# A change to a kernel

A Trainium2 kernel in raw Bass. Each change is traced through the code before it is run; then its result is given, and at the end why.

## The inputs

From the reference program:

~~~python
kernel_name = 'mk_flamingo_gated_d1_seqx_r2_793fd1'
~~~

The reference program's inputs, by name, type and shape:

~~~text
x: float32 [4, 1024, 1024]
ctx_1024: float32 [4, 1024, 512]
g_xattn: float32 [1]
g_ffn: float32 [1]
L0_xattn_in_proj_w: float32 [1024, 512]
L0_xattn_conv_w: float32 [1024, 4]
L0_xattn_conv_b: float32 [1024]
L0_xattn_x_proj_w: float32 [64, 1024]
L0_xattn_dt_proj_w: float32 [1024, 32]
L0_xattn_dt_proj_b: float32 [1024]
L0_xattn_A_log: float32 [1024, 16]
L0_xattn_D: float32 [1024]
L0_ffn_gate_w: float32 [32, 1024]
L0_ffn_gate_bias: float32 [32]
L0_ffn_w1: float32 [32, 1024, 512]
L0_ffn_w2: float32 [32, 512, 1024]
L0_ffn_w3: float32 [32, 1024, 512]
L0_ffn_shared_gate: float32 [1024, 1024]
L0_ffn_shared_up: float32 [1024, 1024]
L0_ffn_shared_down: float32 [1024, 1024]
~~~

## The kernel

This version passes the check below. Parts that the changes do not touch are left out, as marked.

~~~python
from contextlib import ExitStack
import concourse.bass as bass
from concourse import mybir
P = 128
B, L, DM = 4, 1024, 512
DI, NST, DR, DC = 1024, 16, 32, 4
H, F, FS = 1024, 512, 1024
NE, TOPK, NG, TG = 32, 4, 4, 2
CAP = 2 * (2 * 512 * TOPK // NE)
NT = B * L
SCALE, EPS = 2.0, 1e-5
ET = DI // P
KD = DM // P
KH = H // P
# ... lines 15 to 17 left out
HB = 512
NEWTON = 3
# ... lines 20 to 23 left out
TB = 32
NC = L // TB
# ... lines 26 to 33 left out
def after(eng, sem, value):
    if isinstance(value, int):
        if value > 0:
            eng.wait_ge(sem, value)
    else:
        assert value.min_val > 0
        eng.wait_ge(sem, value)
# ... lines 41 to 57 left out
class Steps:
    def __init__(self, eng, sem, per):
        self.eng, self.sem, self.per, self.n, self.turn = eng, sem, per, 0, 0
    def start(self, turn):
        self.turn, self.n = turn, 0
# ... lines 63 to 66 left out
    def then(self, ins, gate=None):
# ... lines 68 to 70 left out
        if gate is not None:
            self.eng.sem_inc(gate, 1)
def inverse_root(st, dve, y, var, tmp):
    st.then(dve.tensor_scalar(tmp[:, 0:1], var, EPS, None, ALU.add))
    st.then(dve.tensor_scalar(tmp[:, 1:2].bitcast(I32), tmp[:, 0:1].bitcast(I32), 1, None, ALU.arith_shift_right))
    st.then(dve.tensor_scalar(y.bitcast(I32), tmp[:, 1:2].bitcast(I32), -1.0, float(0x5F3759DF), ALU.mult, ALU.add))
    for _ in range(NEWTON):
        st.then(dve.scalar_tensor_tensor(out=tmp[:, 1:2], in0=y, scalar=y, in1=tmp[:, 0:1], op0=ALU.mult, op1=ALU.mult))
        st.then(dve.tensor_scalar(tmp[:, 1:2], tmp[:, 1:2], -0.5, 1.5, ALU.mult, ALU.add))
        st.then(dve.tensor_tensor(y, y, tmp[:, 1:2], ALU.mult))
def inverse_roots(st, dve, y, var, tmp):
    st.then(dve.tensor_scalar(tmp[:, 0, :], var, EPS, None, ALU.add))
    st.then(dve.tensor_scalar(tmp[:, 1, :].bitcast(I32), tmp[:, 0, :].bitcast(I32), 1, None, ALU.arith_shift_right))
    st.then(dve.tensor_scalar(y.bitcast(I32), tmp[:, 1, :].bitcast(I32), -1.0, float(0x5F3759DF), ALU.mult, ALU.add))
    for _ in range(NEWTON):
        st.then(dve.tensor_tensor(tmp[:, 1, :], y, y, ALU.mult))
        st.then(dve.tensor_tensor(tmp[:, 1, :], tmp[:, 1, :], tmp[:, 0, :], ALU.mult))
        st.then(dve.tensor_scalar(tmp[:, 1, :], tmp[:, 1, :], -0.5, 1.5, ALU.mult, ALU.add))
        st.then(dve.tensor_tensor(y, y, tmp[:, 1, :], ALU.mult))
def mamba_inputs(nc, io, dr):
# ... lines 91 to 101 stand in the diff
        a_neg = sb("a_neg", [P, ET, NST + 1])
        ident = sb("ident1", [P, P])
# ... lines 104 to 122 stand in the diff
        vT = psV[:].rearrange("p (t c) -> p t c", c=P)
        s_w = sem("p1_weights")
        s_first = sem("p1_first_operands")
        s_w2 = sem("p1_in_proj_rest")
        s_ctx = sem("p1_ctx_loaded")
        s_psx = sem("p1_in_projected")
        s_cv = sem("p1_conv_steps")
        s_conv = sem("p1_conv_done")
# ... lines 131 to 136 stand in the diff
        s_exp = sem("p1_exp_done")
        s_ln = sem("p1_ln_done")
        s_cs = sem("p1_correction_steps")
        s_cor = sem("p1_correction")
        s_lc = sem("p1_log1p")
        s_dl = sem("p1_delta")
        s_du = sem("p1_du")
        s_dutr = sem("p1_du_transposed")
        s_duhi = sem("p1_du_heads")
        s_dulo = sem("p1_du_rests")
        s_dust = [sem(f"p1_du_stored{i}") for i in range(2)]
        s_st = [sem(f"p1_delta_stored{i}") for i in range(SR)]
        s_ust = [sem(f"p1_u_stored{i}") for i in range(2 * ET)]
        s_xs = sem("p1_x_loaded_for_stats")
        s_bn = sem("p1_bn_stats")
        s_fence = sem("p1_dve_gate")
        s_mv = sem("p1_mean_and_variance")
        s_rt = sem("p1_root_steps")
        s_z = sem("p1_z_scales")
        s_xz = [sem(f"p1_xz_loaded{i}") for i in range(2)]
        s_sz = sem("p1_gate")
        s_sztr = sem("p1_gate_transposed")
        s_szev = sem("p1_gate_copied")
        s_szst = sem("p1_gate_stored")
        s_bttr = sem("p1_b_transposed")
        s_bthi = sem("p1_b_heads")
        s_btlo = sem("p1_b_rests")
        s_btst = sem("p1_b_stored")
        s_a = sem("p1_a")
        s_a2 = sem("p1_a2")
        s_ast = sem("p1_a_stored")
        block = ctx.enter_context(nc.Block())
        f32 = lambda ap: ap.bitcast(F32)
        def steps(body):
            for s in range(Q + DUT + 1):
                body(s)
        def on_tile(s, lag, do):
            if 0 <= s - lag < Q:
                do(s - lag)
        def passed(s, lag):
            return min(max(s - lag + 1, 0), Q)
        def batch_at(s, et):
            return s // ET - 1 if s % ET == et and 0 < s // ET <= B else None
        def u_at(q, start=0, size=L):
            return u[:, (q // ET) % 2, q % ET, start:start + size]
        def times_u(eng, q):
# ... lines 183 to 195 stand in the diff
                sp.dma_start(dst, src).then_inc(s_w, 16)
            sp.dma_start(ctxT[:, 0, :, HB:L], ctx_src[0][:, :, HB:L]).then_inc(s_ctx, 16)
            sp.dma_start(w_in[:, :, HB:DI], w_src[:, :, HB:DI]).then_inc(s_w2, 16)
            def x_tile(q):
                return io["x"][q // ET, (q % ET) * P:(q % ET + 1) * P, :]
            def load_stats(q):
                after(sp, s_bn, q)
                sp.dma_start(xs[:], x_tile(q)).then_inc(s_xs, 16)
            def load_z(q):
                after(sp, s_sztr, q - 1)
                sp.dma_start(xz[:, q % 2, :], x_tile(q)).then_inc(s_xz[q % 2], 16)
            def load_ctx(b):
                after(sp, s_psx, (b - 1) * ET)
                sp.dma_start(ctxT[:, b % 2], ctx_src[b]).then_inc(s_ctx, 16)
            def store_u(q):
                sp.wait_ge(s_u, q + 1)
                sp.dma_start(dr["u"][q], u_at(q)).then_inc(s_ust[q % (2 * ET)], 16)
            def store_c(b):
                sp.wait_ge(s_xd, b + 1)
                sp.dma_start(dr["c"][b], xd[DR + NST:DR + 2 * NST, :]).then_inc(s_cst, 16)
            def store_b(b):
                sp.wait_ge(s_bthi, b + 1)
                sp.wait_ge(s_btlo, b + 1)
                for c in range(4):
                    sp.dma_start(dr["bT"][b, c].rearrange("(t p) n -> p t n", p=P), f32(bT[:, c % 2])).then_inc(s_btst, 16)
            def store_delta(q):
                sp.wait_ge(s_dl, q + 1)
                sp.dma_start(dr["dl"][q], rbuf[:, q % SR, :]).then_inc(s_st[q % SR], 16)
            def store_gate(q):
                sp.wait_ge(s_szev, q + 1)
                sp.dma_start(dr["szT"][q], szT[:]).then_inc(s_szst, 16)
            def store_du(q):
                for part, ready in ((0, s_duhi), (1, s_dulo)):
                    sp.wait_ge(ready, q + 1)
                    sp.dma_start(dr["duT"][q, part].rearrange("(t p) e -> p t e", p=P), f32(duT[:, part]))\
                        .then_inc(s_dust[part], 16)
            def step(s):
                on_tile(s, 0, load_stats)
                on_tile(s, DUT, store_du)
                if s % ET == 1 and s // ET + 1 < B:
                    load_ctx(s // ET + 1)
                on_tile(s, XP, store_u)
                on_tile(s, LOG + 1, store_delta)
                b = batch_at(s, 3)
                if b is not None:
                    store_c(b)
                b = batch_at(s, 4)
                if b is not None:
                    store_b(b)
                on_tile(s, ZS - 1, load_z)
                on_tile(s, SZT, store_gate)
# ... lines 247 to 250 left out
            sp.wait_ge(s_cst, 16 * B)
            sp.wait_ge(s_btst, 64 * B)
            for s in s_ust:
                sp.wait_ge(s, 16 * B // 2)
            for s in s_st:
                sp.wait_ge(s, 16 * Q // SR)
            for s in (*s_dust, s_szst):
                sp.wait_ge(s, 16 * Q)
        @block.tensor
        def _(pe):
            pe.wait_ge(s_first, 32)
            def in_proj(q, hb):
                b, et = q // ET, q % ET
                if et == 0 and hb == 0 and b:
                    pe.wait_ge(s_ctx, b * 16 + 16)
                if q == 0 and hb == 1:
                    pe.wait_ge(s_ctx, 16)
                if q == HB // P and hb == 0:
                    pe.wait_ge(s_w2, 16)
                if hb == 0:
                    after(pe, s_conv, q - 1)
                for k in range(KD):
                    mm = pe.matmul(psX[q % 2][:, hb * HB:(hb + 1) * HB], w_in[:, k, et * P:(et + 1) * P],
                                   ctxT[:, b % 2, k, hb * HB:(hb + 1) * HB], start=(k == 0), stop=(k == KD - 1))
                if hb:
                    mm.then_inc(s_psx, 1)
# ... lines 277 to 294 stand in the diff
                mm.then_inc(s_xp, 1)
# ... lines 296 to 340 stand in the diff
                after(act, s_btst, b * 64)
                act.activation(bT[:, 0], vT[:, :, 0:NST], ACT.Copy).then_inc(s_bthi, 1)
            def u_silu(q):
# ... lines 344 to 351 stand in the diff
            def gate_copy(q):
                act.wait_ge(s_sztr, q + 1)
                after(act, s_szst, q * 16)
                act.activation(szT[:], vT, ACT.Copy).then_inc(s_szev, 1)
# ... lines 356 to 368 stand in the diff
                    for e in (q - 1, q):
                        act.activation(ebuf[:, e % SR, :], ebuf[:, e % SR, :], ACT.Exp, scale=-1.0).then_inc(s_exp, 1)
                    act.wait_ge(s_exp, q + 1)
                    after(act, s_dl, q - SR + 1)
                    for e in (q - 1, q):
                        act.activation(lbuf[:, e % SR, :], ebuf[:, e % SR, :], ACT.Ln, bias=1.0).then_inc(s_ln, 1)
            def step(s):
                on_tile(s, DUT, du_head)
                on_tile(s, USILU, u_silu)
                on_tile(s, ZS, z_silu)
                b = batch_at(s, 2)
# ... lines 380 to 389 stand in the diff
            cv = Steps(dve, s_cv, DC - 1)
            cs = Steps(dve, s_cs, 1)
            rt = Steps(dve, s_rt, 3 + 4 * NEWTON)
            def gate_stats(q):
                dve.wait_ge(s_xs, q * 16 + 16)
                after(dve, s_mv, q)
                dve.bn_stats(stats[:, 0:6], xs[:, 0:HB])
# ... lines 397 to 413 stand in the diff
                after(dve, s_ust[q % (2 * ET)], (q // (2 * ET)) * 16)
                after(dve, s_du, q - 2 * ET + 1)
                cv.start(q)
                cv.then(dve.tensor_scalar(u_at(q), px[:, :], conv_w[:, et, DC - 1:DC], conv_b[:, et:et + 1],
                                          ALU.mult, ALU.add))
                for k in range(1, DC):
                    ins = dve.scalar_tensor_tensor(out=u_at(q, k, L - k), in0=px[:, 0:L - k],
                                                   scalar=conv_w[:, et, DC - 1 - k:DC - k], in1=u_at(q, k, L - k),
                                                   op0=ALU.mult, op1=ALU.add)
                    if k < DC - 1:
                        cv.then(ins)
                    else:
                        ins.then_inc(s_conv, 1)
                cv.end()
            def correction(q):
                cs.start(q)
                dve.wait_ge(s_exp, q + 1)
                dve.wait_ge(s_ln, q + 1)
                after(dve, s_cor, q)
                cs.then(dve.tensor_scalar(cbuf[:], ebuf[:, q % SR, :], 1.0, 1.0, ALU.add, ALU.subtract))
                dve.tensor_tensor(ebuf[:, q % SR, :], ebuf[:, q % SR, :], cbuf[:], ALU.subtract).then_inc(s_cor, 1)
# ... lines 435 to 441 stand in the diff
                dve.tensor_tensor(bT[:, 1], vT[:, :, 0:NST], f32(bT[:, 0]), ALU.subtract).then_inc(s_btlo, 1)
# ... lines 443 to 457 stand in the diff
            steps(step)
        @block.gpsimd
        def _(pool):
            def delta(q):
                e = q % SR
                pool.wait_ge(s_ln, q + 1)
# ... lines 464 to 469 stand in the diff
            steps(lambda s: on_tile(s, LOG, delta))
def selective_scan(nc, io, dr):
    with ExitStack() as ctx:
        sb = lambda name, shape, dt=F32: ctx.enter_context(nc.sbuf_tensor(name, shape, dt))
        sem = Semaphores(nc, ctx)
        NU = B * ET
        SETS = NU * NST
        PARTS = 4
        CP = NC // PARTS
        HR = 3
        AHEAD, BEHIND = 3, 6
        GATED, ADDED, SKIPPED = 1, 3, 8
        ident = sb("ident2", [P, P])
        skip = sb("skip", [P, P])
        gate = sb("gate2", [P, 1])
        m = sb("m", [P, NST // GN, NC, TB, GN], F32R)
        duT = sb("du_taps", [P, NC, P], F32R)
        c = sb("c", [P, NST, L])
        ad = sb("ad", [P, 2, NST + 1])
        dl = sb("dl", [P, 2, L])
        dbu = sb("dbu", [P, 2, GN, L])
        h = sb("h", [P, HR, L])
        aux = sb("aux", [P, ET, P])
        xl = sb("xl", [P, ET, P])
        da = [ctx.enter_context(nc.psum_tensor(f"da{i}", [P, L], F32)) for i in range(2)]
        psb = ctx.enter_context(nc.psum_tensor("psb", [P, CP, TB, GN], F32))
        psy = ctx.enter_context(nc.psum_tensor("psy", [P, ET, P], F32))
# ... lines 497 to 525 left out
        def _(sp):
# ... lines 527 to 530 left out
            def load_du(i, r):
                after(sp, s_mm, (i - 1) * NST + NST - PARTS + r + 1 if i else 0)
                for k in range(4):
                    sp.dma_start(f32(duT[k * TB:(k + 1) * TB, r * CP:(r + 1) * CP, :]),
                                 dr["duT"][i, k // 2].rearrange("(k p) e -> p k e", p=TB)[:, r * CP:(r + 1) * CP, :])\
                        .then_inc(s_du[r], 16)
            def load_m(b, g):
# ... lines 538 to 541 left out
                src = dr["bT"][b].rearrange("k (c t) n -> k c t n", t=TB)
                for t in range(TB):
                    sp.dma_start(f32(m[t::TB, g, :, t, :]), src[:, :, t, g * GN:(g + 1) * GN]).then_inc(s_m[g], 16)
# ... lines 545 to 547 left out
            def tile_of(ap, b, et):
                return ap[b].rearrange("(t p) (e c) -> e p t c", p=P, c=P)[et]
# ... lines 550 to 555 left out
            def load_x(i):
                after(sp, s_xst, i * 16)
                sp.dma_start(xl[:], tile_of(io["x"], i // ET, i % ET)).then_inc(s_xl, 16)
# ... lines 559 to 576 left out
            for i in range(NU):
                b = i // ET + 1
                turn = i % ET == ET - 1 and b < B
# ... lines 580 to 608 left out
        def _(act):
            act.dma_start(gate[:], io["g_x"].partition_broadcast(P)).then_inc(s_c, 16)
            act.dma_start(ident[:], io["ident"]).then_inc(s_c, 16)
            act.wait_ge(s_c, 32)
            act.activation(gate[:], gate[:], ACT.Tanh).then_inc(s_gate, 1)
            def copy_input(k):
# ... lines 615 to 619 left out
                act.activation(dbu[:, g % 2, :, r * CP * TB:(r + 1) * CP * TB],
                               psb[:].rearrange("p c t n -> p n (c t)"), ACT.Copy).then_inc(s_ev, 1)
            def unit(i, n, k):
# ... lines 623 to 627 left out
                if n == 2:
                    after(act, s_skip, i)
                    act.activation(skip[:], ident[:], ACT.Copy, scale=ad[:, i % 2, NST:NST + 1]).then_inc(s_sk, 1)
# ... lines 631 to 634 left out
        def _(dve):
            for g in (0, 2):
                dve.memset(f32(m[:, g]), 0.0).then_inc(s_zero[g], 1)
            def gate_tile(i):
                dve.wait_ge(s_szl, i * 16 + 16)
                dve.wait_ge(s_ys, i * NST + NST)
                dve.scalar_tensor_tensor(out=aux[:], in0=psy[:], scalar=gate[:, 0:1], in1=aux[:],
                                         op0=ALU.mult, op1=ALU.mult).then_inc(s_gated, 1)
            def unit(i, n, k):
# ... lines 644 to 646 left out
                dve.tensor_tensor_scan(h[:, k % HR, :], da[k % 2][:, :], dbu[:, (k // GN) % 2, k % GN, :], 0.0, ALU.mult,
                                       ALU.add).then_inc(s_scan, 1)
# ... lines 649 to 654 left out
        def _(pool):
            for g in (1, 3):
                pool.memset(f32(m[:, g]), 0.0).then_inc(s_zero[g], 1)
            def add_x(i):
                pool.wait_ge(s_gated, i + 1)
                pool.wait_ge(s_xl, i * 16 + 16)
                pool.tensor_tensor(xl[:], xl[:], aux[:], ALU.add).then_inc(s_x1, 1)
            def unit(i, n, k):
# ... lines 663 to 665 left out
                pool.tensor_tensor(h[:, k % HR, :], h[:, k % HR, :], c[:, n, :], ALU.mult).then_inc(s_hc, 1)
# ... lines 667 to 671 left out
        def _(pe):
            pe.wait_ge(s_c, 32)
            def multiply_b(k):
# ... lines 675 to 680 left out
                for j in range(CP):
                    mm = pe.matmul(psb[:, j], duT[:, r * CP + j, :], m[:, g, r * CP + j], start=True, stop=True)
                mm.then_inc(s_mm, 1)
            def add_state(k):
# ... lines 685 to 688 left out
                for t in range(ET):
                    mm = pe.matmul(psy[:, t, :], h[:, k % HR, t * P:(t + 1) * P], ident[:], is_transpose=True,
                                   start=(n == 0 and t % 4 == 0), stop=(n == NST - 1 and t % 4 == 3))
                mm.then_inc(s_ys, 1)
                if n == SKIPPED:
                    pe.wait_ge(s_sk, i + 1)
                    pe.wait_ge(s_ut, i * 16 + 16)
                    for t in range(ET):
                        mm = pe.matmul(psy[:, t, :], ut[:, t * P:(t + 1) * P], skip[:], start=False, stop=False)
                    mm.then_inc(s_skip, 1)
# ... lines 699 to 703 left out
def shared_pass(nc, io, dr, part, slots, weights, out=None):
    route = part == 0
    with ExitStack() as ctx:
        nm = lambda name: f"{name}_s{part}"
        sb = lambda name, shape, dt=F32: ctx.enter_context(nc.sbuf_tensor(nm(name), shape, dt))
        ps = lambda name, shape: ctx.enter_context(nc.psum_tensor(nm(name), shape, F32))
        named = Semaphores(nc, ctx)
        sem = lambda name: named(nm(name))
        EG = NE // NG
        KF = HB // P
        WN = KH * HB
        raw = sb("raw", [P, 2, WN])
        wsp = sb("wsp", [P, 3, 2, WN], F32R)
        ident = sb("ident", [P, P])
# ... lines 718 to 721 left out
        sg = sb("sg", [P, HB])
        hT = sb("hT", [P, 2, KF, P], F32R)
        ac = sb("ac", [P, 2, H])
        psG, psU = ps("psG", [P, HB]), ps("psU", [P, HB])
        psO, psX, psH = ps("psO", [P, H]), ps("psXT", [P, 2, 4, P]), ps("psH", [P, KF, P])
        if route:
            psR = ps("psR", [P, HB])
# ... lines 729 to 732 left out
            bias = sb("bias", [P, NE])
# ... lines 734 to 739 left out
            stats, mv, root, rstd = sb("stats", [P, 12]), sb("mv", [P, 2]), sb("root", [P, 2]), sb("rstd", [P, 1])
# ... lines 741 to 755 left out
        NC = 8 if route else 2
# ... lines 757 to 783 left out
        if out is not None:
# ... lines 785 to 791 left out
        def _(sp):
            consts = [(gate[:], io["g_f"].partition_broadcast(P)), (ident[:], io["ident"])]
            if route:
                consts += [(tri[:], io["tri"]), (iota[:], io["iota"].partition_broadcast(P)),
                           (lower[:].rearrange("p a b -> p (a b)"), io["lower"].partition_broadcast(P)),
                           (bias[:], io["gate_b"].partition_broadcast(P)), (tok[:], io["tok"]),
                           (gw[:], io["gate_w"].rearrange("(k p) e -> p k e", p=P))]
            for dst, src in consts:
                sp.dma_start(dst, src).then_inc(s_c, 16)
# ... lines 801 to 806 left out
            cols = slice(part * HB, (part + 1) * HB)
            for m, src in enumerate((io["w_sg"][:, cols], io["w_su"][:, cols], io["w_sd"][cols, :])):
                blocks = (KF if m == 2 else KH) // 2
                for half in range(2):
                    if m == 2:
                        sp.wait_ge(s_wlo, half + 1)
                    sp.dma_start(raw[:, m % 2, halves[half]].rearrange("p (k f) -> p k f", k=blocks),
                                 src.rearrange("(h k p) f -> h p k f", h=2, p=P)[half]).then_inc(s_raw[m % 2][half], 16)
# ... lines 815 to 837 left out
        if route:
            @block.gpsimd
            def _(pool):
# ... lines 841 to 846 left out
                def pair(j):
                    for par in range(2):
                        t, first, early, last = split(j, par)
                        if not (isinstance(j, int) and j == 0):
                            pool.wait_ge(s_sct[par], j * 16 * TOPK)
                            pool.tensor_tensor(tok[:, par:par + 1], tok[:, par:par + 1], step[:], ALU.add).then_inc(s_tok, 1)
# ... lines 853 to 881 left out
        def _(pe):
# ... lines 883 to 885 left out
            def x_transpose(t, par, j):
# ... lines 887 to 891 left out
                for k in range(KH):
                    mm = pe.transpose(psX[:, k // 4, k % 4, :], xn[:, par, k * P:(k + 1) * P], ident[:])
                mm.then_inc(s_xtr, 1)
            def product(dst, lhs, rhs, done):
                for n, (l, r) in enumerate(zip(lhs, rhs)):
                    pe.matmul(dst, l[0], r[0], start=(n == 0), stop=False)
                    pe.matmul(dst, l[0], r[1], start=False, stop=False)
                    mm = pe.matmul(dst, l[1], r[0], start=False, stop=(n == len(lhs) - 1))
                if done is not None:
                    mm.then_inc(done, 1)
            def up(dst, m, par, done):
                product(dst[:], [[xT[:, par, c, k, :] for c in range(2)] for k in range(KH)],
                        [[wsp[:, m, c, k * HB:(k + 1) * HB] for c in range(2)] for k in range(KH)], done)
            def down(t):
                pe.wait_ge(s_hlo, t + 1)
                after(pe, s_ac if route else s_half, t)
                for hb in range(H // HB):
                    product(psO[:, hb * HB:(hb + 1) * HB], [[hT[:, c, k, :] for c in range(2)] for k in range(KF)],
                            [[wsp[:, 2, c, k * H + hb * HB:k * H + (hb + 1) * HB] for c in range(2)] for k in range(KF)],
                            s_d if hb else None)
            def pair(j):
                for par in range(2):
# ... lines 914 to 919 left out
                    if route:
                        after(pe, s_posr, t)
                        for k in range(KH):
                            mm = pe.matmul(psR[:, 0:NE], xTf[:, par, k, :], gw[:, k, :], start=(k == 0), stop=(k == KH - 1))
                        mm.then_inc(s_lg, 1)
# ... lines 925 to 942 left out
            def h_transpose(t):
                pe.wait_ge(s_h, t + 1)
                after(pe, s_hlo, t)
                for k in range(KF):
                    mm = pe.transpose(psH[:, k, :], sg[:, k * P:(k + 1) * P], ident[:])
                mm.then_inc(s_htr, 1)
# ... lines 949 to 953 left out
        def _(act):
            act.wait_ge(s_c, 16 * NC)
            act.activation(gate[:], gate[:], ACT.Tanh).then_inc(s_tanh, 1)
            def x_head(t, par):
                act.wait_ge(s_xtr, t + 1)
                after(act, s_u, t - 1)
                for hb in range(2):
                    ks = slice(4 * hb, 4 * hb + 4)
                    act.activation(xT[:, par, 0, ks, :], psX[:, hb], ACT.Copy).then_inc(s_xhi, 1)
                    if route:
                        act.activation(xTf[:, par, ks, :], psX[:, hb], ACT.Copy).then_inc(s_xhi, 1)
# ... lines 965 to 981 left out
            def h_head(t):
                act.wait_ge(s_htr, t + 1)
                after(act, s_d, t)
                act.activation(hT[:, 0], psH[:], ACT.Copy).then_inc(s_hhi, 1)
            def scaled_out(t, j, par):
                act.wait_ge(s_d, t + 1)
                after(act, s_acst[par], j * 16)
                act.activation(ac[:, par, :], psO[:], ACT.Copy, scale=gate[:, 0:1]).then_inc(s_ac, 1)
            x_head(0, 0)
            for m in range(3):
                for half in range(2):
                    act.wait_ge(s_raw[m % 2][half], 16 * (m // 2 + 1))
                    act.activation(wsp[:, m, 0, halves[half]], raw[:, m % 2, halves[half]], ACT.Copy).then_inc(s_whi, 1)
# ... lines 995 to 1002 left out
        def _(dve):
            f32 = lambda ap: ap.bitcast(F32)
            XH = 4 if route else 2
            def x_rest(t, par):
                for hb in range(2):
                    ks = slice(4 * hb, 4 * hb + 4)
                    dve.wait_ge(s_xhi, XH * t + XH // 2 * (hb + 1))
                    dve.tensor_tensor(xT[:, par, 1, ks, :], psX[:, hb], f32(xT[:, par, 0, ks, :]), ALU.subtract)\
                        .then_inc(s_xlo, 1)
            def h_rest(t):
                dve.wait_ge(s_hhi, t + 1)
                dve.tensor_tensor(hT[:, 1], psH[:], f32(hT[:, 0]), ALU.subtract).then_inc(s_hlo, 1)
            def multiply(t):
                dve.wait_ge(s_sg, t + 1)
                dve.wait_ge(s_u, t + 1)
                dve.tensor_tensor(sg[:], sg[:], psU[:], ALU.mult).then_inc(s_h, 1)
            def finish(t, j, par):
                dve.wait_ge(s_acl[par], j * 32 + 32)
                dve.wait_ge(s_y[par], j * 16 * TOPK + 16 * TOPK)
                for k in range(TOPK):
                    if k:
                        dve.wait_ge(s_sum, t * SUMS + k)
                    dve.scalar_tensor_tensor(out=ac[:, par, :], in0=y[:, par, k, :], scalar=weights[:, bass.ds(t * TOPK + k, 1)],
                                             in1=ac[:, par, :], op0=ALU.mult, op1=ALU.add).then_inc(s_sum, 1)
                dve.wait_ge(s_d, t + 1)
                dve.scalar_tensor_tensor(out=x1t[:, par, :], in0=psO[:], scalar=gate[:, 0:1], in1=x1t[:, par, :],
                                         op0=ALU.mult, op1=ALU.add).then_inc(s_half, 1)
                dve.wait_ge(s_half, t + 1)
                dve.wait_ge(s_sum, t * SUMS + TOPK)
                dve.tensor_tensor(ac[:, par, :], ac[:, par, :], x1t[:, par, :], ALU.add).then_inc(s_sum, 1)
# ... lines 1033 to 1037 left out
            def norm(t, j, par):
# ... lines 1039 to 1041 left out
                dve.bn_stats(stats[:, 0:6], xt[:, par, 0:HB])
                ln.then(dve.bn_stats(stats[:, 6:12], xt[:, par, HB:H]), s_fence)
                ln.then(dve.bn_aggr(mv[:], stats[:]))
                inverse_root(ln, dve, rstd[:], mv[:, 1:2], root)
                after(dve, s_xtr, t - 1)
                after(dve, s_xnst[par], j * 16)
                dve.tensor_scalar(xn[:, par, :], xt[:, par, :], mv[:, 0:1], rstd[:], ALU.subtract,
                                  ALU.mult).then_inc(s_xn, 1)
                ln.end()
            def choose(t):
# ... lines 1052 to 1054 left out
                st.then(dve.tensor_scalar(scores[:], th[:], 0.5, 0.5, ALU.mult, ALU.add))
                st.then(dve.tensor_tensor(scf, scores[:], bias[:], ALU.add), s_fence)
# ... lines 1057 to 1059 left out
                st.then(dve.tensor_tensor(gs[:], gm[:, :, 0], gm[:, :, 1], ALU.add))
# ... lines 1061 to 1064 left out
                st.then(dve.tensor_tensor(eq[:], eq[:], lower[:], ALU.mult))
                st.then(dve.tensor_tensor(gt[:], gt[:], eq[:], ALU.add))
                st.then(dve.tensor_reduce(rank[:], gt[:], AX, ALU.add))
                st.then(dve.tensor_scalar(rank[:], rank[:], float(TG), None, ALU.is_lt))
                st.then(dve.tensor_tensor(sc[:], sc[:], rank[:].unsqueeze(2).to_broadcast([P, NG, EG]), ALU.mult), s_fence)
# ... lines 1070 to 1075 left out
                dve.tensor_reduce(mask[:], oh[:].rearrange("p k e -> p e k"), AX, ALU.add).then_inc(s_mask, 1)
                st.then(dve.tensor_tensor(ow[:], oh[:], scores[:].unsqueeze(1).to_broadcast([P, TOPK, NE]), ALU.mult))
                st.then(dve.tensor_reduce(w4[:], ow[:], AX, ALU.add))
                st.then(dve.tensor_reduce(ws[:, 0:1], w4[:], AX, ALU.add))
                st.then(dve.tensor_scalar(ws[:, 0:1], ws[:, 0:1], 1e-20, None, ALU.add))
                st.then(dve.reciprocal(ws[:, 1:2], ws[:, 0:1]))
                st.then(dve.tensor_scalar(w4[:], w4[:], ws[:, 1:2], gate2[:, 0:1], ALU.mult, ALU.mult))
                assert st.n == CHOICE
            def queue(t, j, par):
                st.resume(t, CHOICE)
                dve.wait_ge(s_pos, t + 1)
                dve.tensor_tensor(ow[:], oh[:], psR[:, NE:2 * NE].unsqueeze(1).to_broadcast([P, TOPK, NE]),
                                  ALU.mult).then_inc(s_posr, 1)
                dve.wait_ge(s_mask, t + 1)
                dve.wait_ge(s_posr, t + 1)
                dve.tensor_tensor(run[:], run[:], mask[:], ALU.add).then_inc(s_run, 1)
                dve.wait_ge(s_run, t + 1)
                st.then(dve.tensor_reduce(pos[:], ow[:], AX, ALU.add))
                st.then(dve.tensor_scalar(over[:], pos[:], float(CAP), float(DROPPED), ALU.is_ge, ALU.mult))
                st.then(dve.scalar_tensor_tensor(out=sf[:], in0=idx[:], scalar=float(CAP), in1=pos[:], op0=ALU.mult,
                                                 op1=ALU.add))
                st.then(dve.tensor_tensor(sf[:], sf[:], over[:], ALU.add))
                after(dve, s_sct[par], j * 16 * TOPK)
                dve.tensor_copy(si[:, par, :], sf[:]).then_inc(s_slot, 1)
                dve.scalar_tensor_tensor(out=weights[:, bass.ds(t * TOPK, TOPK)], in0=pos[:], scalar=float(CAP), in1=w4[:],
                                         op0=ALU.is_lt, op1=ALU.mult)
# ... lines 1102 to 1119 left out
            if route:
                dve.wait_ge(s_init, 1)
                dve.tensor_scalar(gate2[:], gate[:], SCALE, None, ALU.mult)
                norm(0, 0, 0)
            x_rest(0, 0)
            for m in range(3):
                for half in range(2):
                    dve.wait_ge(s_whi, 2 * m + half + 1)
                    dve.tensor_tensor(wsp[:, m, 1, halves[half]], raw[:, m % 2, halves[half]],
                                      f32(wsp[:, m, 0, halves[half]]), ALU.subtract).then_inc(s_wlo, 1)
# ... lines 1130 to 1137 left out
def experts(nc, io, dr):
    with ExitStack() as ctx:
        sb = lambda name, shape, dt=F32: ctx.enter_context(nc.sbuf_tensor(name, shape, dt))
        ps = lambda name, shape: ctx.enter_context(nc.psum_tensor(name, shape, F32))
        sem = Semaphores(nc, ctx)
        KF = F // P
# ... lines 1144 to 1147 left out
        ident = sb("ident4", [P, P])
# ... lines 1149 to 1156 left out
        psO = [ps(f"psO4{t}", [P, HB]) for t in range(2)]
# ... lines 1158 to 1181 left out
        def rounds(e):
            last = isinstance(e, int) and e == NE - 1
            kept = [r for r in ROUNDS if r[0] == "h" or not last]
            return [(kind, t, hb, HEAD + e * NR + n, n % 2) for n, (kind, t, hb) in enumerate(kept)]
# ... lines 1186 to 1191 left out
        def _(sp):
# ... lines 1193 to 1195 left out
            def load_matrix(e, j, x, m):
                c = (3 * x + m) % 2
                after(sp, s_wlo, 3 * e + m - 1)
                src = (io["w1"], io["w3"], io["w2"])[m][e]
                sp.dma_start(raw[:, c, :].rearrange("p (k f) -> p k f", k=KF if m == 2 else KH),
                             src.rearrange("(k p) f -> p k f", p=P)).then_inc(s_raw[c], 16)
# ... lines 1202 to 1204 left out
            sp.dma_start(ident[:], io["ident"]).then_inc(s_c, 16)
# ... lines 1206 to 1250 left out
        def _(pe):
            pe.wait_ge(s_c, 16)
            def transpose_round(kind, t, hb, n, bank, e):
# ... lines 1254 to 1258 left out
                src = sg[:, t, :] if kind == "h" else xg[:, t, hb * HB:(hb + 1) * HB]
                for k in range(4):
                    mm = pe.transpose(psT[bank][:, k, :], src[:, k * P:(k + 1) * P], ident[:])
                mm.then_inc(s_tr, 1)
            def product(dst, lhs, rhs, done):
                for n, (l, r) in enumerate(zip(lhs, rhs)):
                    pe.matmul(dst, l[0], r[0], start=(n == 0), stop=False)
                    pe.matmul(dst, l[0], r[1], start=False, stop=False)
                    mm = pe.matmul(dst, l[1], r[0], start=False, stop=(n == len(lhs) - 1))
                mm.then_inc(done, 1)
            def weights_of(x, m, k, c0):
                slot = (3 * x + m) % WR
                width = H if m == 2 else F
                return [wsp[:, slot, part, k * width + c0:k * width + c0 + HB] for part in range(2)]
            def expert(e, j, x):
                for m, dst, done, read in ((0, psG, s_g, s_sg), (1, psU, s_u, s_h)):
                    pe.wait_ge(s_wlo, 3 * e + m + 1)
                    for t in range(TPE):
# ... lines 1277 to 1280 left out
                        product(dst[t][:], [[xT[:, t, part, k, :] for part in range(2)] for k in range(KH)],
                                [weights_of(x, m, k, 0) for k in range(KH)], done)
                for kind, t, hb, n, bank in rounds(e):
                    transpose_round(kind, t, hb, n, bank, e if kind == "h" else e + 1)
                pe.wait_ge(s_wlo, 3 * e + 3)
                rest = {(kind, t): n for kind, t, hb, n, bank in rounds(e)}
                for t in range(TPE):
                    pe.wait_ge(s_tlo, rest["h", t] + 1)
                    for hb in range(2):
                        after(pe, (s_oa, s_ob)[hb], TPE * e + t)
                        product(psO[hb][:], [[hT[:, t, part, k, :] for part in range(2)] for k in range(KF)],
                                [weights_of(x, 2, k, hb * HB) for k in range(KF)], s_d)
# ... lines 1293 to 1295 left out
        def splits(eng, e, step):
            for kind, t, hb, n, bank in rounds(e):
                dst = hT[:, t, :, :, :] if kind == "h" else xT[:, t, :, 4 * hb:4 * hb + 4, :]
                step(kind, t, n, bank, dst, e)
        @block.scalar
        def _(act):
            def head(kind, t, n, bank, dst, e):
# ... lines 1303 to 1305 left out
                elif e is not None:
                    act.wait_ge(s_u, TPE * e + TPE)
                act.activation(dst[:, 0], psT[bank][:], ACT.Copy).then_inc(s_thi, 1)
            def matrix_head(e, j, x, m):
# ... lines 1310 to 1315 left out
                act.activation(wsp[:, slot, 0, :], raw[:, c, :], ACT.Copy).then_inc(s_whi, 1)
            def out_half(e, t):
                act.wait_ge(s_d, 4 * e + 2 * t + 1)
                after(act, s_obst[t], e * 16)
                act.activation(ob[:, t, 0:HB], psO[0][:], ACT.Copy).then_inc(s_oa, 1)
# ... lines 1321 to 1344 left out
        def _(dve):
            def rest(kind, t, n, bank, dst, e):
                dve.wait_ge(s_thi, n + 1)
                dve.tensor_tensor(dst[:, 1], psT[bank][:], f32(dst[:, 0]), ALU.subtract).then_inc(s_tlo, 1)
            def matrix_rest(e, j, x, m):
                c, slot = (3 * x + m) % 2, (3 * x + m) % WR
                dve.wait_ge(s_whi, 3 * e + m + 1)
                dve.tensor_tensor(wsp[:, slot, 1, :], raw[:, c, :], f32(wsp[:, slot, 0, :]), ALU.subtract).then_inc(s_wlo, 1)
            def out_half(e, t):
                dve.wait_ge(s_d, 4 * e + 2 * t + 2)
                after(dve, s_obst[t], e * 16)
                dve.tensor_copy(ob[:, t, HB:H], psO[1][:]).then_inc(s_ob, 1)
            def expert(e, j, x):
# ... lines 1358 to 1362 left out
                for t in range(TPE):
                    dve.wait_ge(s_sg, TPE * e + t + 1)
                    dve.wait_ge(s_u, TPE * e + t + 1)
                    dve.tensor_tensor(sg[:, t, :], sg[:, t, :], psU[t][:], ALU.mult).then_inc(s_h, 1)
# ... lines 1367 to 1376 left out
def program(nc, io, out):
    assert FS == 2 * HB
    dt = lambda name, shape, t=F32: nc.dram_tensor(name, shape, t, kind="Internal").ap()
    dr = {k: dt("scratch_" + k, s) for k, s in dict(
        a=(ET, P, NST + 1), x1=(B, L, H), u=(B * ET, P, L), dl=(B * ET, P, L), szT=(B * ET, P, ET, P),
# ... lines 1382 to 1391 left out
def kernel(x, ctx_1024, g_xattn, g_ffn, L0_xattn_in_proj_w, L0_xattn_conv_w, L0_xattn_conv_b, L0_xattn_x_proj_w,
# ... lines 1393 to 1399 left out
    arrays = dict(
# ... lines 1401 to 1404 left out
        ident=np.eye(P, dtype=np.float32), tri=np.triu(np.ones((P, P), np.float32), 1),
# ... lines 1406 to 1410 left out
    io = {k: nc.dram_tensor("in_" + k, a.shape, mybir.dt.from_np(a.dtype), kind="ExternalInput").ap()
# ... lines 1412 to 1416 left out
~~~

## The check

Each version is built for the chip and then run in the instruction-level simulator with its race detector on. The run must end, and the outputs must be finite and agree with the reference within bounds. A version can fail by a data race, a semaphore race, a deadlock, NaN or inf, wrong values, a read of memory that it has not written, or a refusal by the build. The simulator fills memory that was never written with NaN and refuses most reads of bytes that still belong to an earlier tile. The race detector takes semaphore waits and drains, with what follows from them, as order. Queue order serves between TensorE's matmuls and transposes, except in the row-tile case below; on another engine it does not order a compute instruction's write after an earlier compute instruction's read, whatever the distance. It also counts as data races, when nothing orders them, two engines on one PSUM bank and 32-partition quadrant, reads included; two matmuls from different row tiles of one tiling mode into one bank and quadrant; and two Pool instructions in which different Q7 cores both read or both write the same 16 partitions, the cores being counted from each operand's start partition. A wait on an engine's compute instruction covers its earlier compute instructions. Most reads of SBUF or PSUM bytes last written under another tensor's name are refused, padding included.

## Change 1, to the kernel above

~~~diff
--- before.py
+++ after.py
@@ -91,11 +91,11 @@
     with ExitStack() as ctx:
         sb = lambda name, shape, dt=F32: ctx.enter_context(nc.sbuf_tensor(name, shape, dt))
         sem = Semaphores(nc, ctx)
-        Q, SR = B * ET, 4
-        USILU, XP, ZS, SZT, DT, LOG, DUT = 1, 2, ET, ET + 1, ET + 2, ET + 4, ET + 6
+        Q, SR, ZG = B * ET, 4, 4
+        USILU, XP, ZS, SZT, DT, LOG, DUT = 1, 2, ZG, ZG + 1, ET + 2, ET + 4, ET + 6
         w_in = sb("w_in", [P, KD, DI])
         w_x = sb("w_x", [P, ET, DR + 2 * NST])
-        w_dt = sb("w_dt", [DR, DI])
+        w_dts = sb("w_dt_split", [P, DI], F32R)
         conv_w = sb("conv_w", [P, ET, DC])
         conv_b = sb("conv_b", [P, ET])
         dt_b = sb("dt_b", [P, ET])
@@ -104,19 +104,21 @@
         ctxT = sb("ctxT", [P, 2, KD, L])
         u = sb("u", [P, 2, ET, L])
         xd = sb("xd", [DR + 2 * NST, L])
+        xds = sb("xd_split", [P, L], F32R)
         ebuf = sb("ebuf", [P, SR, L])
         rbuf = sb("rbuf", [P, SR, L])
         lbuf = sb("lbuf", [P, SR, L])
         cbuf = sb("cbuf", [P, L])
+        w_dt = cbuf[:, 0:DI]
         xs = sb("xs", [P, L])
         xz = sb("xz", [P, 2, L])
         szT = sb("szT", [P, ET, P])
         duT = sb("duT", [P, 2, ET, P], F32R)
         bT = sb("bT", [P, 2, ET, NST], F32R)
         stats = sb("stats", [P, 12])
-        mv = sb("mv", [P, ET, 2])
-        rstd = sb("rstd", [P, 2, 2, ET])
-        root = sb("root", [P, 2, ET])
+        mv = sb("mv", [P, ZG, 2])
+        rstd = sb("rstd", [P, 2, 2, ZG])
+        root = sb("root", [P, 2, ZG])
         psX = [ctx.enter_context(nc.psum_tensor(f"psX{i}", [P, L], F32)) for i in range(2)]
         psV = ctx.enter_context(nc.psum_tensor("psV", [P, L], F32))
         psD = ctx.enter_context(nc.psum_tensor("psD", [DR + 2 * NST, L], F32))
@@ -131,6 +133,11 @@
         s_u = sem("p1_u_ready")
         s_xp = sem("p1_xproj_done")
         s_xd = sem("p1_xd_ready")
+        s_xdhi = sem("p1_xd_heads")
+        s_xdlo = sem("p1_xd_rests")
+        s_wdhi = sem("p1_dt_weight_heads")
+        s_wdlo = sem("p1_dt_weight_rests")
+        s_relu = sem("p1_relu_done")
         s_cst = sem("p1_c_stored")
         s_dt = sem("p1_step_sizes")
         s_abs = sem("p1_abs_done")
@@ -183,13 +190,20 @@
             eng.wait_ge(s_dl, q + 1)
             eng.tensor_tensor(ebuf[:, q % SR, :], rbuf[:, q % SR, :], u_at(q), ALU.mult).then_inc(s_du, 1)
         tail = lambda q: q >= Q - LOG
+        late = lambda q: q >= Q - ET
+        def du_bank(q):
+            bank = psX[q % 2] if q + DUT >= Q else psV
+            return bank[:].rearrange("p (t c) -> p t c", c=P)
+        def b_before(s):
+            return min(max((s - 4) // ET, 0), B)
         @block.sync
         def _(sp):
             w_src = io["w_in"].rearrange("(k p) e -> p k e", p=P)
             ctx_src = io["ctxT"].rearrange("b (k p) l -> b p k l", p=P)
             sp.dma_start(w_in[:, :, 0:HB], w_src[:, :, 0:HB]).then_inc(s_first, 16)
             sp.dma_start(ctxT[:, 0, :, 0:HB], ctx_src[0][:, :, 0:HB]).then_inc(s_first, 16)
-            for dst, src in ((w_x[:], io["w_x"].rearrange("(t p) k -> p t k", p=P)), (w_dt[:], io["w_dt"]),
+            for dst, src in ((w_x[:], io["w_x"].rearrange("(t p) k -> p t k", p=P)),
+                             *((w_dt[k * DR:(k + 1) * DR], io["w_dt"]) for k in range(P // DR)),
                              (conv_w[:], io["conv_w"].rearrange("(t p) k -> p t k", p=P)),
                              (conv_b[:], io["conv_b"]), (dt_b[:], io["dt_b"]),
                              (a_neg[:], io["a_log_d"].rearrange("(t p) k -> p t k", p=P)), (ident[:], io["ident"])):
@@ -277,18 +291,24 @@
             def dt_proj(q):
                 et = q % ET
                 if et == 0:
-                    pe.wait_ge(s_xd, q // ET + 1)
-                after(pe, s_duhi, passed(q + DT, DUT))
-                after(pe, s_dulo, passed(q + DT, DUT))
+                    pe.wait_ge(s_xdhi, 2 * (q // ET + 1))
+                    pe.wait_ge(s_xdlo, 2 * (q // ET + 1))
+                if q == 0:
+                    pe.wait_ge(s_wdlo, 2)
+                after(pe, s_duhi, min(passed(q + DT, DUT), Q - DUT))
+                after(pe, s_dulo, min(passed(q + DT, DUT), Q - DUT))
                 after(pe, s_szev, passed(q + DT - 1, SZT))
+                after(pe, s_abs, q)
+                after(pe, s_relu, q - (Q - ET))
                 for hb in range(2):
-                    mm = pe.matmul(psV[:, hb * HB:(hb + 1) * HB], w_dt[:, et * P:(et + 1) * P],
-                                   xd[0:DR, hb * HB:(hb + 1) * HB], start=True, stop=True)
+                    mm = pe.matmul(psV[:, hb * HB:(hb + 1) * HB], w_dts[:, et * P:(et + 1) * P],
+                                   xds[:, hb * HB:(hb + 1) * HB], start=True, stop=True)
                 mm.then_inc(s_dt, 1)
             def x_proj(q):
                 pe.wait_ge(s_u, q + 1)
                 if q % ET == 0:
                     after(pe, s_xd, q // ET)
+                    after(pe, s_xdlo, 2 * (q // ET))
                 for hb in range(2):
                     mm = pe.matmul(psD[:, hb * HB:(hb + 1) * HB], w_x[:, q % ET, :], u_at(q, hb * HB, HB),
                                    start=(q % ET == 0), stop=(q % ET == ET - 1))
@@ -296,45 +316,59 @@
             def gate_transpose(q):
                 pe.wait_ge(s_sz, q + 1)
                 after(pe, s_abs, passed(q + SZT, DT))
-                after(pe, s_bthi, (q + SZT - 3) // ET)
-                after(pe, s_btlo, (q + SZT - 3) // ET)
+                after(pe, s_relu, passed(q + SZT, DT) - (Q - ET))
+                after(pe, s_bthi, b_before(q + SZT))
+                after(pe, s_btlo, b_before(q + SZT))
                 for t in range(ET):
                     mm = pe.transpose(vT[:, t, :], xz[:, q % 2, t * P:(t + 1) * P], ident[:])
                 mm.then_inc(s_sztr, 1)
             def b_transpose(b):
                 pe.wait_ge(s_xd, b + 1)
+                after(pe, s_szev, passed((b + 1) * ET + 3, SZT))
                 after(pe, s_abs, passed((b + 1) * ET + 3, DT))
+                after(pe, s_relu, passed((b + 1) * ET + 3, DT) - (Q - ET))
                 for t in range(ET):
                     mm = pe.transpose(vT[:, t, 0:NST], xd[DR:DR + NST, t * P:(t + 1) * P], ident[DR:DR + NST, DR:DR + NST])
                 mm.then_inc(s_bttr, 1)
             def du_transpose(q):
                 pe.wait_ge(s_du, q + 1)
-                after(pe, s_szev, passed(q + DUT - 1, SZT))
-                after(pe, s_abs, passed(q + DUT - 1, DT))
+                if q + DUT < Q:
+                    after(pe, s_szev, passed(q + DUT - 1, SZT))
+                    after(pe, s_abs, passed(q + DUT - 1, DT))
+                    after(pe, s_bthi, b_before(q + DUT))
+                    after(pe, s_btlo, b_before(q + DUT))
+                else:
+                    pe.wait_ge(s_conv, Q)
+                    pe.wait_ge(s_duhi, q - 1)
+                    pe.wait_ge(s_dulo, q - 1)
                 for t in range(ET):
-                    mm = pe.transpose(vT[:, t, :], ebuf[:, q % SR, t * P:(t + 1) * P], ident[:])
+                    mm = pe.transpose(du_bank(q)[:, t, :], ebuf[:, q % SR, t * P:(t + 1) * P], ident[:])
                 mm.then_inc(s_dutr, 1)
             def step(s):
                 if s == 1:
-                    pe.wait_ge(s_w, 16 * 7)
+                    pe.wait_ge(s_w, 16 * 10)
                 on_tile(s, DUT, du_transpose)
                 on_tile(s, 0, lambda q: in_proj(q, 0))
                 on_tile(s, DT, dt_proj)
                 on_tile(s, 0, lambda q: in_proj(q, 1))
+                on_tile(s, SZT, gate_transpose)
+                on_tile(s, XP, x_proj)
                 b = batch_at(s, 3)
                 if b is not None:
                     b_transpose(b)
-                on_tile(s, SZT, gate_transpose)
-                on_tile(s, XP, x_proj)
             steps(step)
         @block.scalar
         def _(act):
-            act.wait_ge(s_w, 16 * 7)
+            act.wait_ge(s_w, 16 * 10)
+            act.activation(w_dts[:], w_dt, ACT.Copy).then_inc(s_wdhi, 1)
             act.activation(a_neg[:, :, 0:NST], a_neg[:, :, 0:NST], ACT.Exp).then_inc(s_a, 1)
             def low_rank(b):
                 act.wait_ge(s_xp, b * ET + ET)
                 after(act, s_cst, b * 16)
                 after(act, s_bttr, b)
+                after(act, s_dt, b * ET)
+                for k in range(2):
+                    act.activation(xds[k * DR:(k + 1) * DR, :], psD[0:DR, :], ACT.Copy).then_inc(s_xdhi, 1)
                 act.activation(xd[:, :], psD[:, :], ACT.Copy).then_inc(s_xd, 1)
             def b_head(b):
                 act.wait_ge(s_bttr, b + 1)
@@ -344,8 +378,8 @@
                 act.wait_ge(s_conv, q + 1)
                 act.activation(u_at(q), u_at(q), ACT.Silu).then_inc(s_u, 1)
             def z_silu(q):
-                et, par = q % ET, (q // ET) % 2
-                act.wait_ge(s_z, q // ET + 1)
+                et, par = q % ZG, (q // ZG) % 2
+                act.wait_ge(s_z, q // ZG + 1)
                 act.wait_ge(s_xz[q % 2], (q // 2) * 16 + 16)
                 act.activation(xz[:, q % 2, :], xz[:, q % 2, :], ACT.Silu, bias=rstd[:, par, 1, et:et + 1],
                                scale=rstd[:, par, 0, et:et + 1]).then_inc(s_sz, 1)
@@ -356,13 +390,14 @@
             def du_head(q):
                 act.wait_ge(s_dutr, q + 1)
                 after(act, s_dust[0], q * 16)
-                act.activation(duT[:, 0], vT, ACT.Copy).then_inc(s_duhi, 1)
+                act.activation(duT[:, 0], du_bank(q), ACT.Copy).then_inc(s_duhi, 1)
             def softplus(q):
                 et = q % ET
                 act.wait_ge(s_dt, q + 1)
                 after(act, s_st[q % SR], (q // SR) * 16)
                 after(act, s_dutr, q - SR + 1)
-                act.activation(rbuf[:, q % SR, :], psV[:, :], ACT.Relu, bias=dt_b[:, et:et + 1])
+                if not late(q):
+                    act.activation(rbuf[:, q % SR, :], psV[:, :], ACT.Relu, bias=dt_b[:, et:et + 1])
                 act.activation(ebuf[:, q % SR, :], psV[:, :], ACT.Abs, bias=dt_b[:, et:et + 1]).then_inc(s_abs, 1)
                 if q % 2:
                     act.wait_ge(s_abs, q + 1)
@@ -380,10 +415,10 @@
                 if b is not None:
                     low_rank(b)
                 on_tile(s, DT, softplus)
+                on_tile(s, SZT, gate_copy)
                 b = batch_at(s, 3)
                 if b is not None:
                     b_head(b)
-                on_tile(s, SZT, gate_copy)
             steps(step)
         @block.vector
         def _(dve):
@@ -397,17 +432,17 @@
                 dve.bn_stats(stats[:, 6:12], xs[:, HB:L]).then_inc(s_bn, 1)
                 dve.wait_ge(s_bn, q + 1)
                 dve.sem_inc(s_fence, 1)
-                if q % ET == 0:
-                    after(dve, s_z, q // ET)
-                dve.bn_aggr(mv[:, q % ET, :], stats[:, :]).then_inc(s_mv, 1)
-            def gate_scales(b):
-                rt.start(b)
-                dve.wait_ge(s_mv, b * ET + ET)
-                after(dve, s_sz, (b - 1) * ET)
-                inverse_roots(rt, dve, rstd[:, b % 2, 0, :], mv[:, :, 1], root)
+                if q % ZG == 0:
+                    after(dve, s_z, q // ZG)
+                dve.bn_aggr(mv[:, q % ZG, :], stats[:, :]).then_inc(s_mv, 1)
+            def gate_scales(g):
+                rt.start(g)
+                dve.wait_ge(s_mv, g * ZG + ZG)
+                after(dve, s_sz, (g - 1) * ZG)
+                inverse_roots(rt, dve, rstd[:, g % 2, 0, :], mv[:, :, 1], root)
                 rt.end()
-                dve.scalar_tensor_tensor(out=rstd[:, b % 2, 1, :], in0=mv[:, :, 0], scalar=-1.0,
-                                         in1=rstd[:, b % 2, 0, :], op0=ALU.mult, op1=ALU.mult).then_inc(s_z, 1)
+                dve.scalar_tensor_tensor(out=rstd[:, g % 2, 1, :], in0=mv[:, :, 0], scalar=-1.0,
+                                         in1=rstd[:, g % 2, 0, :], op0=ALU.mult, op1=ALU.mult).then_inc(s_z, 1)
             def convolve(q):
                 et, px = q % ET, psX[q % 2]
                 dve.wait_ge(s_psx, q + 1)
@@ -435,7 +470,17 @@
             def du_rest(q):
                 dve.wait_ge(s_duhi, q + 1)
                 after(dve, s_dust[1], q * 16)
-                dve.tensor_tensor(duT[:, 1], vT, f32(duT[:, 0]), ALU.subtract).then_inc(s_dulo, 1)
+                dve.tensor_tensor(duT[:, 1], du_bank(q), f32(duT[:, 0]), ALU.subtract).then_inc(s_dulo, 1)
+            def relu(q):
+                dve.wait_ge(s_dt, q + 1)
+                after(dve, s_st[q % SR], (q // SR) * 16)
+                dve.tensor_scalar(rbuf[:, q % SR, :], psV[:, :], dt_b[:, q % ET:q % ET + 1], 0.0, ALU.add,
+                                  ALU.max).then_inc(s_relu, 1)
+            def xd_rest(b):
+                dve.wait_ge(s_xdhi, 2 * b + 2)
+                for k in range(2):
+                    dve.tensor_tensor(xds[(2 + k) * DR:(3 + k) * DR, :], psD[0:DR, :], f32(xds[0:DR, :]),
+                                      ALU.subtract).then_inc(s_xdlo, 1)
             def b_rest(b):
                 dve.wait_ge(s_bthi, b + 1)
                 after(dve, s_btst, b * 64)
@@ -443,15 +488,23 @@
             def step(s):
                 on_tile(s, DUT, du_rest)
                 on_tile(s, 0, gate_stats)
-                if s % ET == ET - 1 and s < Q:
-                    gate_scales(s // ET)
+                if s % ZG == ZG - 1 and s < Q:
+                    gate_scales(s // ZG)
                 if s == 0:
                     dve.wait_ge(s_a, 1)
                     dve.tensor_scalar(a_neg[:, :, 0:NST], a_neg[:, :, 0:NST], -1.0, None, ALU.mult).then_inc(s_a2, 1)
-                    dve.wait_ge(s_w, 16 * 7)
+                    dve.wait_ge(s_w, 16 * 10)
+                    dve.wait_ge(s_wdhi, 1)
+                    for k in (1, 3):
+                        dve.tensor_tensor(w_dts[k * DR:(k + 1) * DR], w_dt[k * DR:(k + 1) * DR],
+                                          f32(w_dts[k * DR:(k + 1) * DR]), ALU.subtract).then_inc(s_wdlo, 1)
+                b = batch_at(s, 2)
+                if b is not None:
+                    xd_rest(b)
                 on_tile(s, LOG, correction)
                 on_tile(s, LOG + 1, lambda q: times_u(dve, q) if tail(q) else None)
                 on_tile(s, 0, convolve)
+                on_tile(s, DT, lambda q: relu(q) if late(q) else None)
                 b = batch_at(s, 3)
                 if b is not None:
                     b_rest(b)
@@ -464,6 +517,7 @@
                 pool.wait_ge(s_cor, q + 1)
                 pool.tensor_tensor(lbuf[:, e, :], lbuf[:, e, :], ebuf[:, e, :], ALU.add).then_inc(s_lc, 1)
                 pool.wait_ge(s_lc, q + 1)
+                after(pool, s_relu, q + 1 - (Q - ET))
                 pool.tensor_tensor(rbuf[:, e, :], rbuf[:, e, :], lbuf[:, e, :], ALU.add).then_inc(s_dl, 1)
                 if not tail(q):
                     times_u(pool, q)
~~~

### Trace

1. Hunks in order.
- Constants: `ZG = 4`, `ZS = 4`, `SZT = 5`; `DT = 10`, `LOG = 12`, `DUT = 14` keep their values.
- Buffers: `w_dt` becomes a view of `cbuf`; `w_dts` and `xds` are new [128, ·] F32R tensors; `mv`, `rstd`, `root` shrink to ZG.
- Semaphores: `s_xdhi`, `s_xdlo`, `s_wdhi`, `s_wdlo`, `s_relu`.
- Helpers: `late`, `du_bank` (psX in the tail), `b_before`. Four `w_dt` loads on `s_w`.
- PE: `dt_proj` uses `w_dts`/`xds` with K=128; `x_proj`, `gate_transpose`, `b_transpose` and `du_transpose` get other waits; `b_transpose` moves to the end of the step; `s_w` target is 160.
- ACT: copy into `w_dts`, two copies of `psD` into `xds`, Relu skipped when late, `gate_copy` moved before `b_head`.
- DVE: groups of ZG, `relu`, `xd_rest`, weight rests. Pool: a wait on `s_relu`.

2. Weight counts: the loop on `s_w` issues w_x 1, w_dt 4, conv_w, conv_b, dt_b, a_neg, ident 5, so 10 × 16 = 160, which meets `16 * 10`. The rows loaded are 0-31, 32-63, 64-95, 96-127, all written before ACT reads 128 partitions.

3. Split algebra: `w_dts` blocks are hi, lo, hi, lo (`for k in (1, 3)`). `xds` blocks are hi, hi, lo, lo. The four block products are hi·hi, lo·hi, hi·lo, lo·lo, whose sum is the full product. Both SBUF inputs of the weight rest start at the same partition (32 or 96), so no cross-quadrant pair arises.

4. Does `cbuf` get overwritten while `w_dt` is read? `correction(0)` writes it at DVE step 12 after `s_exp >= 1`. That Exp follows ACT's wait on `s_dt`, and `dt_proj(0)` waited `s_wdlo >= 2`, after `s_wdhi >= 1`. The chain covers both readers.

5. Deadlock at step 10: ACT `low_rank(0)` needs `s_xp` 8, and `x_proj(7)` is PE step 9. `dt_proj(0)` needs `s_xdhi` 2 and `s_xdlo` 2; ACT posts the first in step 10 and DVE the second in step 10, before `convolve(10)`. PE's `in_proj(10, 0)` needs `s_conv` 9 only. `z_silu(6)` needs `s_z` 2, from DVE step 7. No cycle here.

6. Who reads `psD` at step 10? ACT issues, in order,
`act.activation(xds[k * DR:(k + 1) * DR, :], psD[0:DR, :], ACT.Copy).then_inc(s_xdhi, 1)` twice, then `act.activation(xd[:, :], psD[:, :], ACT.Copy).then_inc(s_xd, 1)`.
DVE issues `dve.wait_ge(s_xdhi, 2 * b + 2)` and then `dve.tensor_tensor(xds[(2 + k) * DR:...], psD[0:DR, :], ...)`. For b=0 the wait is for 2, which the second head copy gives. The third ACT instruction comes after that increment and is not covered. It reads psD partitions 0-63 in both banks; DVE reads partitions 0-31 in the same two banks. The Trainium skill's PSUM page states that ScalarE-read with VectorE-read on one bank × quadrant collides, and the check counts reads.

7. Is there some other order between the `xd` copy and `xd_rest(0)`? ACT's copy waits for nothing from `s_xdlo`; its waits (`s_xp` 8, `s_cst` 0, `s_bttr` 0, `s_dt` 0) stand before the heads. On DVE, step 10 before `xd_rest` has `gate_stats(10)`, which waits on `s_xs` and `s_bn`. SP issues `load_stats(10)` before `store_c(0)` (step 11) waits on `s_xd`. So no `s_xd` value reaches DVE. The two are unordered, on every turn b.

8. The psV uses after the reorder. At step 11 PE issues `dt_proj(1)`, `gate_transpose(6)`, then `b_transpose(0)`, which waits for `s_szev` 7 and `s_abs` 2. ACT `b_head(0)` and DVE `b_rest(0)` read psV at the end of their step 11. At step 12 PE has no `du_transpose` (it starts at 14); `in_proj(12, 0)` waits `s_conv` 11, from `convolve(10)`. Next is `dt_proj(2)`: `s_duhi` 0, `s_szev` passed(11, 5) = 7, `s_abs` 2, `s_relu` negative. `gate_copy(6)` and `softplus(1)` both precede `b_head(0)` on ACT. Nothing waits for `s_bthi` 1 or `s_btlo` 1, so the matmul may overwrite psV under both readers. `gate_transpose(7)` does wait with `b_before(12)` = 1, but it is issued after `dt_proj(2)`.

9. Middle batches: at step 20 `du_transpose(6)` waits `b_before(20)` = 2 before `dt_proj(10)`, so b=1 is covered; b=2 likewise at 28. For b=3, step 36 takes the else branch of `du_transpose(22)`, which waits only for `s_conv` and du counts up to 21, and `dt_proj(26)` is open as at step 12.

10. Tail banks: `du_bank(q)` for q ≥ 18 uses psX[q % 2] after `s_conv` 32, and `s_duhi`/`s_dulo` q-1 frees the slot used by q-2. For q=18, `s_duhi` 17 is fulfilled and psX is free. `dt_proj` caps its wait at Q-DUT = 18, covering q=17 in psV. That closes.

11. Late relu: ACT Abs and DVE relu both read psV after `s_dt` q+1 for q ≥ 24. ACT: `act.activation(ebuf..., psV, ACT.Abs, ...)`; DVE: `dve.tensor_scalar(rbuf..., psV, ...)`. Neither printed wait orders one against the other: relu waits for `s_dt` and `s_st`, softplus for `s_dt`, `s_st` and `s_dutr`. At step 34, q=24, DVE does wait `s_exp` 23 in `correction(22)`, which is older than Abs 24. This is another read-read collision on psV.

12. Weighing: three unordered PSUM pairs stand, the earliest being `xd` copy against `xd_rest(0)` at step 10, unordered on every schedule and likely overlapping in time, since both become ready on the same increment. The psV write at step 12 and the late relu follow. No deadlock or build refusal was found, so the forecast is a data race on the psD banks.

Verdict before the run: it fails with a data race (chance of passing: 4 in 100).

### Result

The version failed with a data race.

~~~text
PsumBankConflict: PSUM bank conflict (core 0): PE WRITE(psV) and the earlier Activation READ(psV) both use PSUM bank 4, partitions 0-31, and nothing orders them: the earlier instruction is Activation instruction #10 and engine PE is only synchronized with Activation instructions through #9.
Prior Instruction I-2009 : ACT Activation wait:S[p1_gate_transposed]>=1 out=[dt.float32@szT_set:[[1024, 128], [1, 1024]]] in=[dt.float32@psV_set:[[1024, 128], [1, 1024]], 0, 1, 0] func=ActivationFunctionType.Copy  update:S[p1_gate_copied]++1
Current Instruction I-665 :  PE Matmult wait:S[p1_gate]>=2 out=[dt.float32@psV_set:[[1024, 128], [1, 128]]] in=[dt.float32@ident1_set:[[128, 128], [1, 128]], dt.float32@xz_set+1024:[[2048, 128], [1, 128]]] start_tensor_calc=True stop_tensor_calc=True is_transpose=True tile_size=(128, 128) tile_position=(0, 0) 
~~~

## Trying a fix

The message names `gate_transpose(1)` on PE, waiting `p1_gate` >= 2 and writing psV, and `gate_copy(0)` on Activation, still reading it as instruction #10; PE knows Activation through #9. `z_silu(1)` gives that count at ACT step 5, before `gate_copy(0)`. `s_szev` was awaited only in `dt_proj`, formerly issued between these transposes. With `SZT = 5` and `DT = 10`, transposes 1 to 4 run at steps 6 to 9 with no `dt_proj`. The repair must make `gate_transpose(q)` wait for q copies, at the reuse itself. The same slip stands elsewhere: `dt_proj` lacks the B counts at steps 12 and 36, `xd_rest` lacks `s_xd` against the third psD read, and late `relu` lacks `s_abs` against Abs. Steps 6 to 9 and 11 of the trace reach those three.

~~~diff
--- before.py
+++ after.py
@@ -299,4 +299,6 @@
                 after(pe, s_dulo, min(passed(q + DT, DUT), Q - DUT))
                 after(pe, s_szev, passed(q + DT - 1, SZT))
+                after(pe, s_bthi, b_before(q + DT))
+                after(pe, s_btlo, b_before(q + DT))
                 after(pe, s_abs, q)
                 after(pe, s_relu, q - (Q - ET))
@@ -316,4 +318,5 @@
             def gate_transpose(q):
                 pe.wait_ge(s_sz, q + 1)
+                after(pe, s_szev, q)
                 after(pe, s_abs, passed(q + SZT, DT))
                 after(pe, s_relu, passed(q + SZT, DT) - (Q - ET))
@@ -474,4 +477,5 @@
             def relu(q):
                 dve.wait_ge(s_dt, q + 1)
+                dve.wait_ge(s_abs, q + 1)
                 after(dve, s_st[q % SR], (q // SR) * 16)
                 dve.tensor_scalar(rbuf[:, q % SR, :], psV[:, :], dt_b[:, q % ET:q % ET + 1], 0.0, ALU.add,
@@ -479,4 +483,5 @@
             def xd_rest(b):
                 dve.wait_ge(s_xdhi, 2 * b + 2)
+                dve.wait_ge(s_xd, b + 1)
                 for k in range(2):
                     dve.tensor_tensor(xds[(2 + k) * DR:(3 + k) * DR, :], psD[0:DR, :], f32(xds[0:DR, :]),
~~~

Every psV write then follows the readers of the previous contents, and the paired ACT and DVE reads of psD and psV are ordered. The new waits could close a cycle, but each awaits a post from an earlier step, or from the same step where the poster needs nothing that follows the waiter: `low_rank` precedes `softplus`, and `xd_rest` precedes `relu`. The remaining risk is a hidden fault in the reordered tail or in left-out lines. Chance of passing: 84 in 100.

The patched version failed with a data race.

~~~text
RaceCondition: Single-core race (core 0)
WRITE(duT) without proper synchronization with prior op READ(duT) which is DVE instruction #423, but this WRITE is only synchronized with DVE instructions through #422.
Prior Instruction I-3705 : DVE TensorTensor wait:S[p1_du_stored1]>=288 out=[dt.float32r@duT_set+1024:[[2048, 128], [1, 1024]]] in=[dt.float32@psX0_set:[[1024, 128], [1, 1024]], dt.float32@duT_set:[[2048, 128], [1, 1024]]] op=AluOpType.subtract  update:S[p1_du_rests]++1
Current Instruction I-2583 : ACT Activation wait:S[p1_du_stored0]>=304 out=[dt.float32r@duT_set:[[2048, 128], [1, 1024]]] in=[dt.float32@psX1_set:[[1024, 128], [1, 1024]], 0, 1, 0] func=ActivationFunctionType.Copy  update:S[p1_du_heads]++1
~~~

### A second try, on top of the first

The run shows the first fault gone; another that it hid now appears. The waits 288 = 18 × 16 and 304 = 19 × 16 name `du_rest(18)` on DVE, reading `duT[:, 0]` beside psX0, and `du_head(19)` on ACT, writing `duT[:, 0]` from psX1. `du_head` waits for `s_dust[0]`, whose store waits only for `s_duhi`, so it says nothing of `du_rest`. In psV, the next transpose waited for the rest of the preceding tile. Change 1's else branch in `du_transpose` waits for `s_dulo` q - 1, which covers `du_rest(q - 2)` only. The repair must order `du_head(q)` after `du_rest(q - 1)`: q counts of `s_dulo` in `du_head`. Put there, it covers every tail tile, q = 18 included, and lets the transposes keep their two banks.

~~~diff
--- before.py
+++ after.py
@@ -394,4 +394,5 @@
                 act.wait_ge(s_dutr, q + 1)
                 after(act, s_dust[0], q * 16)
+                after(act, s_dulo, q)
                 act.activation(duT[:, 0], du_bank(q), ACT.Copy).then_inc(s_duhi, 1)
             def softplus(q):
~~~

`du_rest(q - 1)` gives count q of `s_dulo` when it has finished reading `duT[:, 0]`, so the next head cannot overwrite it. It runs at the start of DVE step q + 13, one step before `du_head(q)`, and needs only the previous head and store, so no cycle forms. `bT` is safe already, since its store waits for both halves. The risk left is another order in the tail that the psV reuse used to supply. Chance of passing: 85 in 100.

The patched version passed the check.

The run confirms that the six added waits together satisfy the check; the two runs differ by the sixth, no run tested any of the first five alone, and the patched version was not run on a chip. The patch cures both reported races. It gives up `xd_rest` beside the `xd` copy, late `relu` beside Abs, and `du_head(19)` beside `du_rest(18)`. No other tail head was open: `du_transpose(18)` waits for `s_conv` 32, which `convolve(31)` gives after `du_rest(17)`, and from q = 20 DVE itself gives the `s_du` count in `times_u(q)`, after `du_rest(q - 1)`. "awaited only in `dt_proj`" is false: `du_transpose` and `b_transpose` await `s_szev` too. "the next transpose waited" misplaces the psV wait, which stood in `dt_proj`. "so it says nothing of `du_rest`" is too strong: before that store SP waited for `s_dulo` q - 1, which covers `du_rest(q - 2)` but not `du_rest(q - 1)`.

## Why change 1 failed

A writer must follow the last reader of its bytes, and the last reader on another engine of its PSUM bank and 32-partition quadrant. `dt_proj`, which began one step after the gate transposes and stood before them in each PE step, supplied that for psV, and through it for `duT[:, 0]`. Change 1 moved the gate transposes four steps earlier and left `dt_proj` where it was; two tail banks, with the capped wait, ended the order on `duT[:, 0]` for tile 19. A chip could be harmed if copy and transpose overlap: by the Trainium skill's PSUM page they raise `PSUM_COLLISION` and mostly spoil the read; the copy could also take tile 1's values.

The trace in hindsight. The forecast was right, by a wrong cause: no step pairs `gate_copy(0)` with `gate_transpose(1)`. Step 12 decided it on psD.

Step 12 is false in three places. "three unordered PSUM pairs stand" omits the reported pair. "the earliest being `xd` copy against `xd_rest(0)` at step 10" should be step 6, on psV. "both become ready on the same increment" is false of the `xd` copy: its waits stand before the heads, as step 7 says, and it waits for no increment of theirs.

Steps 6, 8 with 9, and 11 recount correctly. The patched version closes all three: `s_xd` in `xd_rest`, `b_before(q + DT)` in `dt_proj`, and the `s_abs` wait before the late `relu`. Their own failures were not run.

Step 10 closes the banks only. "That closes" leaves out the SBUF buffer `duT[:, 0]`, on which the first try's run then failed; `after(act, s_dulo, q)` orders it.

To carry over. When a pipeline stage is moved to an earlier step, run the first steps in which it runs alone: a wait placed in a neighbouring stage protects nothing until that stage starts. Check that the last reader of the PSUM bank is ordered before the writer, by the writer's own wait or by one that its engine has already passed at that step. When a stage gets a second bank, check also the SBUF buffers that the reuse of the single bank kept in order.
